# Deeper product ring, two-slot DMA pair sums for the first three rows, and a re-timed projection schedule

A Trainium2 kernel in raw Bass, reviewed for correctness before it was run.

## The reference

~~~python
import numpy as np
import jax
import jax.numpy as jnp
def _softmax(x, axis=-1):
    return jax.nn.softmax(x, axis=axis)
def _gelu(x):
    return jax.nn.gelu(x, approximate=True)
def _silu(x):
    return jax.nn.silu(x)
def _sigmoid(x):
    return jax.nn.sigmoid(x)
def _layernorm(x, axis=-1, eps=1e-05):
    m = jnp.mean(x, axis=axis, keepdims=True)
    v = jnp.var(x, axis=axis, keepdims=True)
    return (x - m) / jnp.sqrt(v + eps)
def _scatter_add(tgt, idx, src, axis=0):
    return tgt.at[idx].add(src)
def _segment_sum(src, seg, n):
    return jax.ops.segment_sum(src, seg, n)
kernel_name = 'mk_conv_seq_d2_conv_nchw256_r4_748b8f'
def setup_inputs(seed: int=0):
    np.random.seed(seed)
    _w = jnp.asarray
    def _rec_inputs():
        import jax
        import jax.numpy as jnp
        _gk = jax.random.key(seed)
        x = -0.0003929 + 0.9999 * jax.random.normal(jax.random.fold_in(_gk, 1), (4, 64, 32, 32), jnp.float32)
        return x
    x = _rec_inputs()
    def _L0_conv_setup():
        import jax, jax.numpy as jnp
        import numpy as np
        HEADS, LEVELS, POINTS = (8, 1, 4)
        key = jax.random.key(seed)
        ks = jax.random.split(key, 6)
        B, C, H, W = (4, 64, 32, 32)
        s = 0.02
        return {'x': jax.random.normal(ks[0], (B, C, H, W), jnp.float32), 'W_value': jax.random.normal(ks[1], (C, C), jnp.float32) * s, 'b_value': jnp.zeros((C,), jnp.float32), 'W_off': jax.random.normal(ks[2], (C, HEADS * LEVELS * POINTS * 2), jnp.float32) * s, 'b_off': jnp.zeros((HEADS * LEVELS * POINTS * 2,), jnp.float32), 'W_attn': jax.random.normal(ks[3], (C, HEADS * LEVELS * POINTS), jnp.float32) * s, 'b_attn': jnp.zeros((HEADS * LEVELS * POINTS,), jnp.float32), 'W_out': jax.random.normal(ks[4], (C, C), jnp.float32) * s, 'b_out': jnp.zeros((C,), jnp.float32)}
    _L0_conv_all = _L0_conv_setup()
    _L0_conv_in = {k: v for k, v in _L0_conv_all.items() if k in ('W_value', 'b_value', 'W_off', 'b_off', 'W_attn', 'b_attn', 'W_out', 'b_out')}
    del _L0_conv_all
    def _L1_conv_setup():
        import jax, jax.numpy as jnp
        import numpy as np
        from jax import lax
        N, C, H, W = (32, 64, 56, 56)
        K = 3
        BN_EPS = 1e-05
        def _binary_activation(x):
            sq = x * x
            o1 = jnp.where(x < -1.0, -1.0, sq + 2.0 * x)
            o2 = jnp.where(x < 0.0, o1, -sq + 2.0 * x)
            o3 = jnp.where(x < 1.0, o2, 1.0)
            return lax.stop_gradient(jnp.sign(x) - o3) + o3
        def _binarize_weights(w):
            scale = lax.stop_gradient(jnp.mean(jnp.abs(w), axis=(1, 2, 3), keepdims=True))
            cw = jnp.clip(w, -1.0, 1.0)
            return lax.stop_gradient(scale * jnp.sign(w) - cw) + cw
        key = jax.random.key(seed)
        ks = jax.random.split(key, 3)
        x = jax.random.normal(ks[0], (N, C, H, W), dtype=jnp.float32)
        conv_w = jax.random.uniform(ks[1], (C, C, K, K), dtype=jnp.float32) * 0.001
        return {'x': x, 'move0_bias': jnp.zeros((1, C, 1, 1), jnp.float32), 'conv_w': conv_w, 'bn_gamma': jnp.ones((C,), jnp.float32), 'bn_beta': jnp.zeros((C,), jnp.float32), 'move1_bias': jnp.zeros((1, C, 1, 1), jnp.float32), 'prelu_a': jnp.full((C,), 0.25, jnp.float32), 'move2_bias': jnp.zeros((1, C, 1, 1), jnp.float32)}
    _L1_conv_all = _L1_conv_setup()
    _L1_conv_in = {k: v for k, v in _L1_conv_all.items() if k in ('move0_bias', 'conv_w', 'bn_gamma', 'bn_beta', 'move1_bias', 'prelu_a', 'move2_bias')}
    del _L1_conv_all
    return {'x': x, 'L0_conv_W_value': _L0_conv_in['W_value'], 'L0_conv_b_value': _L0_conv_in['b_value'], 'L0_conv_W_off': _L0_conv_in['W_off'], 'L0_conv_b_off': _L0_conv_in['b_off'], 'L0_conv_W_attn': _L0_conv_in['W_attn'], 'L0_conv_b_attn': _L0_conv_in['b_attn'], 'L0_conv_W_out': _L0_conv_in['W_out'], 'L0_conv_b_out': _L0_conv_in['b_out'], 'L1_conv_move0_bias': _L1_conv_in['move0_bias'], 'L1_conv_conv_w': _L1_conv_in['conv_w'], 'L1_conv_bn_gamma': _L1_conv_in['bn_gamma'], 'L1_conv_bn_beta': _L1_conv_in['bn_beta'], 'L1_conv_move1_bias': _L1_conv_in['move1_bias'], 'L1_conv_prelu_a': _L1_conv_in['prelu_a'], 'L1_conv_move2_bias': _L1_conv_in['move2_bias']}
def reference(x, L0_conv_W_value, L0_conv_b_value, L0_conv_W_off, L0_conv_b_off, L0_conv_W_attn, L0_conv_b_attn, L0_conv_W_out, L0_conv_b_out, L1_conv_move0_bias, L1_conv_conv_w, L1_conv_bn_gamma, L1_conv_bn_beta, L1_conv_move1_bias, L1_conv_prelu_a, L1_conv_move2_bias):
    import jax
    import jax.numpy as jnp
    def _L0_conv_ref(x, W_value, b_value, W_off, b_off, W_attn, b_attn, W_out, b_out):
        import jax, jax.numpy as jnp
        import numpy as np
        HEADS, LEVELS, POINTS = (8, 1, 4)
        B, C, H, W = x.shape
        d = C // HEADS
        Nq = H * W
        q = x.reshape(B, C, Nq).transpose(0, 2, 1)
        v = (q @ W_value + b_value).reshape(B, Nq, HEADS, d)
        vflat = v.transpose(0, 2, 3, 1)
        off = (q @ W_off + b_off).reshape(B, Nq, HEADS, LEVELS, POINTS, 2)
        attn = jax.nn.softmax((q @ W_attn + b_attn).reshape(B, Nq, HEADS, LEVELS * POINTS), axis=-1)
        attn = attn.reshape(B, Nq, HEADS, POINTS)
        gy, gx = jnp.meshgrid(jnp.linspace(0.0, 1.0, H), jnp.linspace(0.0, 1.0, W), indexing='ij')
        ref = jnp.stack((gx, gy), axis=-1).reshape(1, Nq, 1, 1, 2)
        norm = jnp.array([W, H], jnp.float32)
        loc = ref + off[:, :, :, 0, :, :] / norm
        ix = loc[..., 0] * W - 0.5
        iy = loc[..., 1] * H - 0.5
        x0f, y0f = (jnp.floor(ix), jnp.floor(iy))
        wx1, wy1 = (ix - x0f, iy - y0f)
        x0, y0 = (x0f.astype(jnp.int32), y0f.astype(jnp.int32))
        def gather(xi, yi):
            valid = ((xi >= 0) & (xi < W) & (yi >= 0) & (yi < H)).astype(jnp.float32)
            idx = jnp.clip(yi, 0, H - 1) * W + jnp.clip(xi, 0, W - 1)
            idx = idx.transpose(0, 2, 1, 3).reshape(B, HEADS, 1, Nq * POINTS)
            g = jnp.take_along_axis(vflat, idx, axis=3)
            m = valid.transpose(0, 2, 1, 3).reshape(B, HEADS, 1, Nq * POINTS)
            return g * m
        def wshape(w):
            return w.transpose(0, 2, 1, 3).reshape(B, HEADS, 1, Nq * POINTS)
        sampled = gather(x0, y0) * wshape((1 - wx1) * (1 - wy1)) + gather(x0 + 1, y0) * wshape(wx1 * (1 - wy1)) + gather(x0, y0 + 1) * wshape((1 - wx1) * wy1) + gather(x0 + 1, y0 + 1) * wshape(wx1 * wy1)
        aw = attn.transpose(0, 2, 1, 3).reshape(B, HEADS, 1, Nq, POINTS)
        out = (sampled.reshape(B, HEADS, d, Nq, POINTS) * aw).sum(-1)
        out = out.transpose(0, 3, 1, 2).reshape(B, Nq, C)
        out = out @ W_out + b_out + q
        return out.transpose(0, 2, 1).reshape(B, C, H, W)
    def _L1_conv_ref(x, move0_bias, conv_w, bn_gamma, bn_beta, move1_bias, prelu_a, move2_bias):
        import jax, jax.numpy as jnp
        import numpy as np
        from jax import lax
        N, C, H, W = (32, 64, 56, 56)
        K = 3
        BN_EPS = 1e-05
        def _binary_activation(x):
            sq = x * x
            o1 = jnp.where(x < -1.0, -1.0, sq + 2.0 * x)
            o2 = jnp.where(x < 0.0, o1, -sq + 2.0 * x)
            o3 = jnp.where(x < 1.0, o2, 1.0)
            return lax.stop_gradient(jnp.sign(x) - o3) + o3
        def _binarize_weights(w):
            scale = lax.stop_gradient(jnp.mean(jnp.abs(w), axis=(1, 2, 3), keepdims=True))
            cw = jnp.clip(w, -1.0, 1.0)
            return lax.stop_gradient(scale * jnp.sign(w) - cw) + cw
        out = _binary_activation(x + move0_bias)
        bw = _binarize_weights(conv_w)
        y = lax.conv_general_dilated(out, bw, window_strides=(1, 1), padding=((1, 1), (1, 1)), dimension_numbers=('NCHW', 'OIHW', 'NCHW'))
        mean = jnp.mean(y, axis=(0, 2, 3), keepdims=True)
        var = jnp.var(y, axis=(0, 2, 3), keepdims=True)
        g = bn_gamma.reshape(1, -1, 1, 1)
        b = bn_beta.reshape(1, -1, 1, 1)
        y = (y - mean) * (g / jnp.sqrt(var + BN_EPS)) + b
        y = y + x
        y = y + move1_bias
        a = prelu_a.reshape(1, -1, 1, 1)
        y = jnp.where(y >= 0.0, y, a * y)
        return y + move2_bias
    def _gn(v, G=32, eps=1e-05):
        B_, C_, H_, W_ = v.shape
        g = v.reshape(B_, G, C_ // G, H_, W_)
        m = jnp.mean(g, axis=(2, 3, 4), keepdims=True)
        s = jnp.var(g, axis=(2, 3, 4), keepdims=True)
        return ((g - m) / jnp.sqrt(s + eps)).reshape(v.shape)
    def _ln_c(v, eps=1e-06):
        m = jnp.mean(v, axis=1, keepdims=True)
        s = jnp.var(v, axis=1, keepdims=True)
        return (v - m) / jnp.sqrt(s + eps)
    def _ln_t(v, eps=1e-05):
        m = jnp.mean(v, axis=-1, keepdims=True)
        s = jnp.var(v, axis=-1, keepdims=True)
        return (v - m) / jnp.sqrt(s + eps)
    def _to_tokens(v):
        B_, C_, H_, W_ = v.shape
        return v.reshape(B_, C_, H_ * W_).transpose(0, 2, 1)
    def _from_tokens(t, like):
        B_, C_, H_, W_ = like.shape
        return t.transpose(0, 2, 1).reshape(B_, C_, H_, W_)
    x = _L0_conv_ref(x, L0_conv_W_value, L0_conv_b_value, L0_conv_W_off, L0_conv_b_off, L0_conv_W_attn, L0_conv_b_attn, L0_conv_W_out, L0_conv_b_out)
    x = _L1_conv_ref(x, L1_conv_move0_bias, L1_conv_conv_w, L1_conv_bn_gamma, L1_conv_bn_beta, L1_conv_move1_bias, L1_conv_prelu_a, L1_conv_move2_bias)
    return x
_drawn_inputs = setup_inputs
def setup_inputs(seed=0):
    import zlib
    import numpy as np
    out = dict(_drawn_inputs(seed))
    spreads = {'L0_conv_b_value': (0.0, 0.1),
     'L0_conv_b_off': (0.0, 0.1),
     'L0_conv_b_attn': (0.0, 0.51),
     'L0_conv_b_out': (0.0, 0.1),
     'L1_conv_move0_bias': (0.0, 0.1),
     'L1_conv_bn_gamma': (1.0, 0.2),
     'L1_conv_bn_beta': (0.0, 0.1),
     'L1_conv_move1_bias': (0.0, 0.1),
     'L1_conv_prelu_a': (0.25, 0.2),
     'L1_conv_move2_bias': (0.0, 0.1)}
    factors = {'L0_conv_W_attn': 4.667, 'L1_conv_conv_w': 8.0}
    for name, (base, spread) in spreads.items():
        noise = np.random.default_rng([zlib.crc32(name.encode()), seed]).standard_normal(out[name].shape)
        drawn = base * np.exp(spread * noise) if base else spread * noise
        out[name] = jnp.asarray(drawn.astype(out[name].dtype))
    for name, factor in factors.items():
        out[name] = (out[name] * factor).astype(out[name].dtype)
    return out
~~~

## The kernel before

This version passed the check below.

Parts that the change does not touch are left out, as marked.

~~~python
from contextlib import ExitStack
import numpy as np
import concourse.bass as bass
from concourse import mybir
F32 = mybir.dt.float32
BF16 = mybir.dt.bfloat16
I32 = mybir.dt.int32
ALU = mybir.AluOpType
ACT = mybir.ActivationFunctionType
AX = mybir.AxisListType
B, C, H, W = 4, 64, 32, 32
HEADS, POINTS = 8, 4
HD = C // HEADS
HP = HEADS * POINTS
NQ = H * W
PAIR = 2
G = B // PAIR
P = PAIR * C
YH = 2
RH = H // YH
HALF = RH * W
NCH = HALF // P
TAPS = 4
NT = TAPS * TAPS
TAP0 = -2
ROWS = YH * TAPS
SUMMED = range(ROWS - 1)
DVE_COLUMNS = [2] + [0] * (ROWS - 1)
GPSIMD_LINES = (0, 1)
ORDER = (1, 0, 2, 3)
HATS = [(yh, k) for yh in range(YH) for k in ORDER]
VP = H + TAPS
HW = W // 2
SEG = HW + TAPS - 1
CP = W + 2
K = 3
BN_EPS = 1e-5
p_bv, p_bo, p_move0, p_gamma, p_beta, p_move1, p_prelu, p_move2 = range(8)
p_off = 8
p_att = p_off + 2
p_pos = p_att + HP
NPRM = p_pos + W
def constants():
    j = np.arange(W)
    second = (j >= W // 2).astype(np.float64)
    sel = np.zeros((P, G, P), np.float32)
    for g in range(G):
        for i in range(PAIR):
            for h in range(HEADS):
                row = g * C + i * HP + h * POINTS
                at = (i ^ g) * C + h * HD
                sel[row:row + POINTS, g, at:at + HD] = 1.0
    eye = np.eye(C)
    avg = np.block([[eye, eye], [eye, eye]]) * 0.5
    diff = np.block([[eye, -eye], [-eye, eye]]) * 0.5
    rows = [j + second, -j, [-(TAP0 + k) for k in range(TAPS)], [0.5, -1.5]]
    rows = np.tile(np.concatenate(rows)[None], (P, 1))
    return np.concatenate([rows, sel.reshape(P, G * P), np.eye(P), avg, diff], 1).astype(np.float32)
def bf16_of(v):
    bits = np.asarray(v, np.float32).view(np.uint32)
    return (bits & np.uint32(0xFFFF0000)).view(np.float32)
def positions_in_parts():
    j = np.arange(W)
    left = (np.linspace(0.0, 1.0, W) * W - 0.5 - j - (j >= W // 2)).astype(np.float32)
    parts = np.zeros((P, W), np.float32)
    for n in range(3):
        parts[n] = bf16_of(left)
# ... lines 68 to 75 left out
c_avg = c_eye + P
c_dif = c_avg + P
NCONST = c_dif + P
def deformable_attention_then_binary_conv(nc, x, const, w_in, w_out, params, w_conv, w_abs, out):
    ctx = ExitStack()
    with ctx:
        def sb(name, shape, dt=F32):
            return ctx.enter_context(nc.sbuf_tensor(name, shape, dt))
        def sem(name):
            return ctx.enter_context(nc.semaphore(name))
        xs = sb("xs", [P, G, NQ])
        cst = sb("cst", [P, NCONST])
        win = sb("win", [P, 3 * PAIR * HP + P])
        wp = win[:, 0:3 * PAIR * HP].rearrange("p (k n) -> p k n", k=3)
        wv = win[:, 3 * PAIR * HP:]
        wo = sb("wo", [P, P])
        ones = sb("ones", [P, P])
        top_ones = sb("top_ones", [P, P])
        ones_b = sb("ones_b", [P, P], BF16)
        pos_b = sb("pos_b", [P, W], BF16)
        prm = sb("prm", [P, NPRM])
        wcf = sb("wcf", [P, K * K * C])
        wab = sb("wab", [P, K * K * C])
        wcb = sb("wcb", [P, K * K, C], BF16)
        vpad = sb("vpad", [P, G, VP, 2, SEG])
        u = sb("u", [P, 2, YH, HALF])
        tab = sb("tab", [P, 2, 2, HALF])
        hat = sb("hat", [P, YH, 2, TAPS, HALF])
        RY = 2
        ays = sb("ays", [P, RY, HALF])
        lsub = sb("lsub", [P, YH, HALF])
        ex = sb("ex", [P, YH, HALF])
        prob = sb("prob", [P, YH, HALF])
        lmax = sb("lmax", [P, YH, HALF // POINTS])
        lsum = sb("lsum", [P, YH, HALF // POINTS])
        lrec = sb("lrec", [P, YH, HALF // POINTS])
        RA, RAP = 3, 4
        a = sb("a", [P, RA, HALF])
        ap = sb("ap", [P, RAP, HALF])
        PR = 8
        prod = sb("prod", [P, PR, G, HALF])
        over_sum = sb("over", [P, 2 * YH])
        overt = sb("overt", [P, 2, HALF])
        overs = sb("overs", [P, 2, HALF])
        flag = sb("flag", [1, 2])
        flagi = sb("flagi", [1, 1], I32)
        x1 = sb("x1", [P, G, NQ])
        x1n = sb("x1n", [P, HALF])
        sg = sb("sg", [P, G, CP, CP], BF16)
        wabs = sb("wabs", [P, K * K * C])
        bns = sb("bns", [P, G * YH, 6])
        mv = sb("mv", [P, 2])
        st = sb("st", [P, 17])
        spare = prod[:].rearrange("p r g n -> p (r g n)")
        def share(i, n, of=spare):
            return of[:, i * NQ:(i + n) * NQ]
        zz, zr, zq, res = (share(2 * i, 2).rearrange("p (g n) -> p g n", g=G) for i in range(4))
        gxy = share(0, 2).rearrange("p (d n) -> p d n", d=2)
        gt = share(2, 2).rearrange("p (d n) -> p d n", d=2)
        gatt, gay, ga = share(4, 1), share(5, 1), share(6, 1)
        gacc = hat[:].rearrange("p y d k n -> p (y d k n)")[:, 0:G * NQ].rearrange("p (g n) -> p g n", g=G)
        banks = [ctx.enter_context(nc.psum_tensor(f"banks{i}", [P, G, HALF], F32)) for i in range(4)]
        bank = [banks[i // 2][:, i % 2, :] for i in range(8)]
        ps_w = [banks[0], banks[1]]
        ps_out = [bank[4], bank[5]]
        ps_att = bank[6]
        ps_ay = bank[7]
        ps_y = [[bank[6], bank[7]], [bank[0], bank[1]]]
        ps_v = [[bank[0], bank[1]], [bank[5], bank[4]]]
        ps_off = [[bank[5], bank[4]], [bank[4], bank[5]]]
        ps_log = [bank[7], bank[4]]
        ps_flag = bank[6]
        ps_pair = bank[4]
        ps_gatt = [bank[0], bank[1]]
        ps_gw = [[bank[4], bank[5]], [bank[6], bank[7]]]
        ps_gout = [[bank[0], bank[1]], [bank[2], bank[3]]]
        s_x = [sem(f"x_in{yh}") for yh in range(YH)]
        s_cst = sem("const_in")
        s_win = sem("weights_in")
# ... lines 155 to 178 left out
        s_w = sem("spread_ready")
        s_p = sem("products_ready")
        s_s2 = [sem("even_pair_sums_ready"), sem("odd_pair_sums_ready")]
        s_acc = sem("units_projected")
        s_ov1 = sem("over_abs")
        s_ov = sem("over_ready")
# ... lines 185 to 225 left out
        def rows(ap):
            return ap.rearrange("p (y x) -> p y x", x=W)
        def along(ap, d):
            n = ap.shape[1]
            return ap.unsqueeze(1).to_broadcast([P, RH, n]) if d == 0 else ap.unsqueeze(2).to_broadcast([P, n, W])
        def grouped(ap):
            return ap.rearrange("p (n k) -> p n k", k=POINTS)
        def spread_points(ap):
            return ap.unsqueeze(2).to_broadcast([P, HALF // POINTS, POINTS])
        def sel_of(g):
            return cst[:, c_sel + g * P:c_sel + (g + 1) * P]
        def v_window(g, yh, ky, kx):
            y0 = yh * RH + ky + yh
            return vpad[:, g, y0:y0 + RH, :, kx:kx + HW].rearrange("p g y a x -> p g (y a) x")
        def values_of(g, yh):
            y0 = yh * RH - TAP0
            r = vpad[:, g, y0:y0 + RH, 0, -TAP0:]
            return bass.AP(r.tensor, r.offset, [r.ap[0], [2 * SEG, RH], [SEG + TAP0, 2], [1, HW + 1]])
        def both_halves(ap):
            r = rows(ap)
            return bass.AP(r.tensor, r.offset, [r.ap[0], [W, RH], [HW - 1, 2], [1, HW + 1]])
        def by_half_row(ap):
            return ap.rearrange("p g (n x) -> p g n x", x=HW)
        def tap_of(t):
            n, column = divmod(t, TAPS)
            yh, row = divmod(n, TAPS)
            return yh, ORDER[row], ORDER[column]
        def is_gpsimds(t):
            return t % TAPS >= DVE_COLUMNS[t // TAPS]
        def own_index(t):
            return sum(is_gpsimds(k) == is_gpsimds(t) for k in range(t))
        def taps_of(gpsimd):
            return [t for t in range(NT * YH) if is_gpsimds(t) == gpsimd]
        def weights_at(t):
            return ap[:, own_index(t) % RAP, :] if is_gpsimds(t) else a[:, own_index(t) % RA, :]
        def wait_for_hat(engine, yh, k):
            engine.wait_ge(s_hat, HATS.index((yh, k)) + 1)
        def products_done(t, g):
            return t + 1 + (g if t == NT * YH - 1 else 0)
        def units_of(n):
            first = TAPS * n
            if n == ROWS - 1:
                return [("tap", t) for t in range(first, first + TAPS)]
            return [("tap", first + 2), ("tap", first + 3), ("sum", n)]
        UNITS_AFTER = {6: [("tap", 2), ("tap", 3)], 7: [("sum", 0)], 17: [("tap", 15), ("sum", 3)], 18: [], 20: [],
                       21: [("tap", 18), ("tap", 19)], 31: [("tap", 28), ("tap", 29)]}
        for n in range(2, ROWS):
            for column in range(3):
                UNITS_AFTER.setdefault(TAPS * n + column, units_of(n - 1)[column:column + 1])
        UNITS = [unit for n in range(ROWS) for unit in units_of(n)]
        UPPER_UNITS = sum(len(units_of(n)) for n in range(TAPS))
        def units_done(unit, g=G - 1):
            at = UNITS.index(unit)
            return at + 1 + (g if at == len(UNITS) - 1 else 0)
        def final_chunk(n):
            yh, k = divmod(n, G)
            return yh, G - 1 - k
        def quadrant(i, g):
            return slice(i * C, (i + 1) * C), slice((i ^ g) * C, (i ^ g) * C + C)
        block = ctx.enter_context(nc.Block())
        @block.sync
        def _(sp):
            sp.dma_start(prm[:], params).then_inc(s_prm, 16)
            sp.dma_start(chunk(xs, 1, 0), chunk_of(x, 1, 0)).then_inc(s_x[0], 16)
            sp.dma_start(cst[:, 0:c_avg], const[:, 0:c_avg]).then_inc(s_cst, 16)
            for g in range(G):
                sp.dma_start(chunk(xs, g, 1), chunk_of(x, g, 1)).then_inc(s_x[1], 16)
            sp.dma_start(wo[:], w_out).then_inc(s_wo, 16)
            sp.dma_start(wcf[:], w_conv).then_inc(s_late, 16)
            sp.dma_start(wab[:], w_abs).then_inc(s_late, 16)
            sp.dma_start(cst[:, c_avg:], const[:, c_avg:]).then_inc(s_late, 16)
            for n in range(G * YH):
                yh, g = final_chunk(n)
                sp.wait_ge(s_res, n + 1)
                if g == 0:
                    sp.dma_start(chunk_of(out, g, yh), chunk(res, g, yh)).then_inc(s_done, 16)
                else:
                    for i in range(PAIR):
                        rows_in, rows_out = quadrant(i, g)
                        sp.dma_start(chunk_of(out, g, yh)[rows_in], chunk(res, g, yh)[rows_out]).then_inc(s_done, 16)
            sp.wait_ge(s_done, 16 * (1 + PAIR) * YH)
        @block.tensor
        def _(pe):
            def base_positions(yh, d):
                at = pos_b[:, 0:W] if d == 0 else pos_b[:, yh * RH:(yh + 1) * RH]
                pe.matmul(ps_off[yh][d][:], ones_b[:], along(at, d), start=True, stop=False, skip_group_check=True)
            def offsets(yh, d):
                for g in range(G):
                    mm = pe.matmul(ps_off[yh][d][g * C:(g + 1) * C, :], wp[:, d, :], chunk(xs, g, yh), start=False, stop=True,
                                   skip_group_check=True)
# ... lines 316 to 319 left out
            def logits(yh):
                for n in range(NCH):
                    for g in range(G):
                        at = n * P + g * C
                        q = yh * HALF + n * P
                        mm = pe.matmul(ps_log[yh][:, at:at + C], xs[:, g, q:q + P], wp[:, 2, :], start=False,
                                       stop=(n == NCH - 1 and g == G - 1), skip_group_check=True)
                mm.then_inc(s_log, 1)
            def values(yh):
# ... lines 329 to 336 left out
                    mm = pe.transpose(ps_att[:, n * P:(n + 1) * P], prob[:, yh, n * P:(n + 1) * P], cst[:, c_eye:c_eye + P])
                mm.then_inc(s_att, 1)
            def spread(t):
                pe.wait_ge(s_ap if is_gpsimds(t) else s_a, own_index(t) + 1)
                if t >= 2:
                    pe.wait_ge(s_p, products_done(t - 2, G - 1))
                for g in range(G):
                    rows_in = slice(g * C, (g + 1) * C)
                    for i in range(PAIR):
                        rows_out = slice(i * C, (i + 1) * C)
                        mm = pe.matmul(ps_w[t % 2][rows_out, g, :], sel_of(g)[rows_in, rows_out], weights_at(t)[rows_in],
                                       start=True, stop=True)
                mm.then_inc(s_w, 1)
            def carry_x(yh):
                if yh == 0:
                    pe.wait_ge(s_vlow, 2)
                else:
                    pe.wait_ge(s_x1, 2)
                for g in range(G):
                    for i in range(PAIR):
                        rows_of_i = slice(i * C, (i + 1) * C)
                        mm = pe.matmul(ps_out[g][rows_of_i], cst[rows_of_i, c_eye + i * C:c_eye + (i + 1) * C],
                                       chunk(xs, g, yh)[rows_of_i], start=True, stop=False, skip_group_check=True)
                mm.then_inc(s_carry, 1)
            def project_image(source, g, last):
                for i in range(PAIR):
                    rows_in, rows_out = quadrant(i, g)
                    mm = pe.matmul(ps_out[g][rows_out], wo[rows_in, rows_in], source[rows_in, g, :], start=False, stop=last,
                                   skip_group_check=True)
                return mm
            def project(unit):
                kind, n = unit
                if unit == UNITS[0]:
                    pe.wait_ge(s_wo, 16)
                    pe.wait_ge(s_carry, 1)
                if unit == UNITS[UPPER_UNITS]:
                    pe.wait_ge(s_carry, 2)
                last = unit in (UNITS[UPPER_UNITS - 1], UNITS[-1])
                if kind == "sum":
                    pe.wait_ge(s_s2[n % 2], 16 * (n // 2 + 1))
                    source = prod[:, TAPS * n % PR]
                else:
                    pe.wait_ge(s_p, products_done(n, 0))
                    source = prod[:, n % PR]
                mm = project_image(source, 0, last)
                if unit == UNITS[-1]:
                    mm.then_inc(s_acc, 1)
                    pe.wait_ge(s_p, products_done(n, 1))
                project_image(source, 1, last).then_inc(s_acc, 1)
            def convolve_row(yh, ky, first_row, last_row):
                for kx in range(K):
                    y0 = yh * RH + first_row + ky
                    for g in range(G):
                        for i in range(PAIR):
                            rows_in, rows_out = quadrant(i, g)
                            mm = pe.matmul(ps_y[yh][g][rows_out, first_row * W:last_row * W], wcb[rows_in, ky * K + kx, :],
                                           sg[rows_in, g, y0:y0 + last_row - first_row, kx:kx + W], start=(ky == 0 and kx == 0),
                                           stop=(ky == K - 1 and kx == K - 1 and last_row == RH), skip_group_check=True)
                return mm
            def convolve_above(ky):
                convolve_row(0, ky, 0, RH if ky < K - 1 else RH - 1)
            def convolve_rest():
                convolve_row(0, 2, RH - 1, RH).then_inc(s_y, 1)
                for ky in range(K):
                    mm = convolve_row(1, ky, 0, RH)
                mm.then_inc(s_y, 1)
            pe.wait_ge(s_zero, 1)
            for n in range(3):
                pe.matmul(bank[6][:, 0:2 * P], ones[:], ones[:].unsqueeze(1).to_broadcast([P, 2, P]), start=True, stop=True)
            pe.wait_ge(s_top, 2)
            pe.wait_ge(s_prm, 16)
            logits_bias(0)
            pe.wait_ge(s_top, 3)
            pe.wait_ge(s_pos, 1)
            for d in range(2):
                base_positions(0, d)
            pe.wait_ge(s_win, 16)
            pe.wait_ge(s_x[0], 32)
            logits(0)
            offsets(0, 0)
            offsets(0, 1)
            values(0)
            pe.wait_ge(s_x[1], 32)
# ... lines 420 to 426 left out
            for t in range(NT * YH):
# ... lines 428 to 437 left out
                if t == NT + 4:
                    carry_x(1)
                for unit in UNITS_AFTER.get(t, []):
                    project(unit)
                if t == 2 * TAPS + 1:
                    pe.wait_ge(s_ay, TAPS)
                    turn(1)
                if t == 28:
                    pe.wait_ge(s_ov, 4)
                    pe.wait_ge(s_ay, ROWS)
                    pe.matmul(ps_flag[0:1, 0:4], ones[:, 0:1], over_sum[:], start=True, stop=True).then_inc(s_fps, 1)
            project(UNITS[-2])
            pe.wait_ge(s_f1, 1)
            pe.wait_ge(s_wc, 1)
            pe.wait_ge(s_sg, 2)
            pe.wait_ge(s_zero, 3)
            convolve_above(0)
            project(UNITS[-1])
            for ky in range(1, K):
                convolve_above(ky)
# ... lines 458 to 484 left out
            pe.end_ifs()
            pe.wait_ge(s_p, products_done(NT * YH - 1, G - 1))
            pe.wait_ge(s_sg, 4)
            convolve_rest()
# ... lines 489 to 493 left out
        def _(act):
# ... lines 495 to 509 left out
            def copy_ay(n):
# ... lines 511 to 513 left out
                if n >= RY:
                    act.wait_ge(s_ap, sum(TAPS - c for c in DVE_COLUMNS[:n - RY + 1]))
                nc.scalar.activation(ays[:, n % RY, :], ps_ay[:], ACT.Identity).then_inc(s_ayc, 1)
            def over(n):
                yh, d = divmod(n, 2)
                if n >= 2:
                    act.wait_ge(s_ov, n - 1)
# ... lines 521 to 563 left out
            nc.scalar.activation(st[:, 16:17], prm[:, p_bo:p_bo + 1], ACT.Identity, bias=prm[:, p_move0:p_move0 + 1]).then_inc(s_mo, 1)
            act.wait_ge(s_acc, UPPER_UNITS)
            nc.scalar.activation(x1n[:], ps_out[1][:], ACT.Identity, bias=prm[:, p_bo:p_bo + 1]).then_inc(s_x1, 1)
            nc.scalar.activation(chunk(x1, 0, 0), ps_out[0][:], ACT.Identity, bias=prm[:, p_bo:p_bo + 1]).then_inc(s_x1, 1)
# ... lines 568 to 589 left out
            for g in range(G):
                act.wait_ge(s_acc, units_done(UNITS[-1], g))
                sign(g, 1, ps_out[g][:], st[:, 16:17], s_sg)
            for i in range(PAIR):
# ... lines 594 to 597 left out
            beyond = act.value_load(flagi[0:1, 0:1], min_val=0, max_val=1)
            with act.If(beyond > 0):
                for n in range(G * YH):
                    yh, g = divmod(n, G)
                    act.wait_ge(s_gx, n + 1)
                    sign(g, yh, chunk(gacc, g, yh), prm[:, p_move0:p_move0 + 1], s_gs)
            act.end_ifs()
            nc.scalar.activation(st[:, 14:15], ones[:, 0:1], ACT.Sqrt)
            act.wait_ge(s_st, 3)
            nc.scalar.activation(st[:, 8:9], st[:, 7:8], ACT.Sqrt).then_inc(s_sd, 1)
            nc.scalar.activation(st[:, 15:16], st[:, 9:10], ACT.Identity, scale=-1.0).then_inc(s_shift, 1)
            act.wait_ge(s_k, 1)
            act.wait_ge(s_shift, 1)
            nc.scalar.activation(st[:, 12:13], st[:, 15:16], ACT.Identity, scale=st[:, 10:11], bias=st[:, 4:5]).then_inc(s_shift, 1)
            act.wait_ge(s_shift, 2)
            nc.scalar.activation(st[:, 13:14], st[:, 12:13], ACT.Identity, scale=prm[:, p_prelu:p_prelu + 1],
                                 bias=prm[:, p_move2:p_move2 + 1]).then_inc(s_shift, 1)
            act.wait_ge(s_shift, 3)
            for n in range(G * YH):
                yh, g = final_chunk(n)
                act.wait_ge(s_z, n + 1)
                nc.scalar.activation(chunk(zr, g, yh), chunk(zz, g, yh), ACT.Relu, bias=st[:, 12:13]).then_inc(s_r, 1)
                if n not in GPSIMD_LINES:
                    nc.scalar.activation(chunk(zq, g, yh), chunk(zz, g, yh), ACT.Identity, bias=st[:, 13:14],
                                         scale=prm[:, p_prelu:p_prelu + 1]).then_inc(s_q, 1)
        @block.gpsimd
        def _(pool):
            pool.memset(ones[:], 1.0).then_inc(s_zero, 1)
            pool.memset(vpad[:].rearrange("p g y a x -> p (g y a x)"), 0.0).then_inc(s_zero, 1)
            pool.memset(sg[:].rearrange("p g y x -> p (g y x)"), 0.0).then_inc(s_zero, 1)
            def weight(t):
                yh, ky, kx = tap_of(t)
                j = own_index(t)
                pool.wait_ge(s_ayc, t // TAPS + 1)
                wait_for_hat(pool, yh, kx)
                if j >= RAP:
                    pool.wait_ge(s_w, taps_of(True)[j - RAP] + 1)
                pool.tensor_tensor(ap[:, j % RAP, :], ays[:, t // TAPS % RY, :], hat[:, yh, 0, kx, :], ALU.mult).then_inc(s_ap, 1)
            def pair_sum(n):
                t = TAPS * n
                pool.wait_ge(s_p, products_done(t + 1, G - 1))
                pool.dma_start(prod[:, t % PR], prod[:, (t + 1) % PR], accum_op=ALU.add).then_inc(s_s2[n % 2], 16)
            weight(2)
            weight(3)
            for n in range(ROWS - 1):
                for column in range(TAPS):
                    weight(TAPS * (n + 1) + column)
                    if column == 1:
                        pair_sum(n)
                if n == 0:
                    pool.wait_ge(s_rec, 2)
                    pool.tensor_tensor(grouped(prob[:, 1, :]), grouped(ex[:, 1, :]), spread_points(lrec[:, 1, :]),
                                       ALU.mult).then_inc(s_prob, 1)
            pool.wait_ge(s_shift, 3)
            for n in GPSIMD_LINES:
                yh, g = final_chunk(n)
                pool.wait_ge(s_z, n + 1)
                pool.tensor_scalar(chunk(zq, g, yh), chunk(zz, g, yh), prm[:, p_prelu:p_prelu + 1], st[:, 13:14], ALU.mult,
                                   ALU.add).then_inc(s_l, 1)
        @block.vector
        def _(dve):
            def softmax_max(yh):
                dve.wait_ge(s_log, yh + 1)
                nc.vector.tensor_reduce(lmax[:, yh, :], grouped(ps_log[yh][:]), AX.X, ALU.max).then_inc(s_max, 1)
            def softmax_sub(yh):
                dve.wait_ge(s_max, yh + 1)
                nc.vector.tensor_tensor(grouped(lsub[:, yh, :]), grouped(ps_log[yh][:]), spread_points(lmax[:, yh, :]),
                                        ALU.subtract).then_inc(s_sub, 1)
            def softmax_sum(yh):
                dve.wait_ge(s_exp, yh + 1)
                nc.vector.tensor_reduce(lsum[:, yh, :], grouped(ex[:, yh, :]), AX.X, ALU.add).then_inc(s_sum, 1)
            def softmax_recip(yh):
                dve.wait_ge(s_sum, yh + 1)
                nc.vector.reciprocal(lrec[:, yh, :], lsum[:, yh, :]).then_inc(s_rec, 1)
            def softmax_scale():
                dve.wait_ge(s_rec, 1)
                nc.vector.tensor_tensor(grouped(prob[:, 0, :]), grouped(ex[:, 0, :]), spread_points(lrec[:, 0, :]),
                                        ALU.mult).then_inc(s_prob, 1)
            def store_upper_values():
                dve.wait_ge(s_zero, 2)
                dve.wait_ge(s_v, 1)
                for g in range(G):
                    nc.vector.tensor_scalar(values_of(g, 0), both_halves(ps_v[0][g][:]), prm[:, p_bv:p_bv + 1], None,
                                            ALU.add).then_inc(s_vp, 1)
            def attend(n):
                yh, row = divmod(n, TAPS)
                dve.wait_ge(s_att, yh + 1)
                if n:
                    dve.wait_ge(s_ayc, n)
                wait_for_hat(dve, yh, ORDER[row])
                nc.vector.tensor_tensor(ps_ay[:], ps_att[:], hat[:, yh, 1, ORDER[row], :], ALU.mult).then_inc(s_ay, 1)
            def weight(t):
                yh, ky, kx = tap_of(t)
                i = own_index(t)
                dve.wait_ge(s_ay, t // TAPS + 1)
                wait_for_hat(dve, yh, kx)
                if i >= RA:
                    dve.wait_ge(s_w, taps_of(False)[i - RA] + 1)
                nc.vector.tensor_tensor(a[:, i % RA, :], ps_ay[:], hat[:, yh, 0, kx, :], ALU.mult).then_inc(s_a, 1)
            def product(t):
                yh, ky, kx = tap_of(t)
                if yh == 0 and ky == TAPS - 1:
                    dve.wait_ge(s_vlow, 2)
                if t >= PR:
                    old = t - PR
                    if old // TAPS in SUMMED and old % TAPS < 2:
                        n = old // TAPS
                        if old % TAPS == 0:
                            dve.wait_ge(s_acc, units_done(("sum", n)))
                        else:
                            dve.wait_ge(s_s2[n % 2], 16 * (n // 2 + 1))
                    else:
                        dve.wait_ge(s_acc, units_done(("tap", old)))
                dve.wait_ge(s_w, t + 1)
                both = slice(0, G)
                for g in ([both] if t < NT * YH - 1 else [slice(g, g + 1) for g in range(G)]):
                    nc.vector.tensor_tensor(by_half_row(prod[:, t % PR, g, :]), by_half_row(ps_w[t % 2][:, g, :]),
                                            v_window(g, yh, ky, kx), ALU.mult).then_inc(s_p, 1)
            def residual_of(yh, g, of, done):
                nc.vector.scalar_tensor_tensor(out=chunk(gacc, g, yh), in0=of[:], scalar=prm[:, p_bo:p_bo + 1],
                                               in1=chunk(xs, g, yh), op0=ALU.add, op1=ALU.add).then_inc(done, 1)
            nc.vector.memset(top_ones[:], 0.0).then_inc(s_top, 1)
            dve.wait_ge(s_top, 1)
            nc.vector.memset(top_ones[0:1, :], 1.0).then_inc(s_top, 1)
            nc.vector.memset(ones_b[:], 1.0).then_inc(s_top, 1)
            dve.wait_ge(s_prm, 16)
            nc.vector.tensor_copy(pos_b[:], prm[:, p_pos:p_pos + W]).then_inc(s_pos, 1)
            softmax_max(0)
            softmax_sub(0)
            softmax_sum(0)
            softmax_recip(0)
            softmax_scale()
            store_upper_values()
            attend(0)
            weight(0)
            softmax_max(1)
            weight(1)
            ROW_AFTER = [1, 3, 6, 10, 14, 18, 22]
            for t in range(NT * YH):
                product(t)
                if t == 0:
                    softmax_sub(1)
                if t == 3:
                    softmax_sum(1)
                if t == 4:
                    softmax_recip(1)
                if t in ROW_AFTER:
                    n = ROW_AFTER.index(t) + 1
                    attend(n)
                if t == NT * YH - 2:
                    dve.wait_ge(s_fps, 1)
                    nc.vector.reduce_sum(flag[:, 0:1], ps_flag[0:1, 0:4], AX.X).then_inc(s_f1, 1)
            dve.wait_ge(s_f1, 1)
            nc.vector.tensor_scalar(flagi[:], flag[:, 0:1], 0.0, None, ALU.is_gt).then_inc(s_flag, 1)
            dve.wait_ge(s_sg, G + 1)
            nc.vector.tensor_scalar(chunk(x1, 0, 1), ps_out[0][:], prm[:, p_bo:p_bo + 1], None, ALU.add).then_inc(s_x1low, 1)
            dve.wait_ge(s_flag, 1)
            beyond = dve.value_load(flagi[0:1, 0:1], min_val=0, max_val=1)
            with dve.If(beyond > 0):
                dve.wait_ge(s_gt, 1)
                for yh in range(YH):
                    nc.vector.tensor_copy(gatt[:, yh * HALF:(yh + 1) * HALF], ps_gatt[yh][:]).then_inc(s_gd, 1)
                    for d in range(2):
                        at = cst[:, c_abs:c_abs + W] if d == 0 else cst[:, c_abs + yh * RH:c_abs + (yh + 1) * RH]
                        nc.vector.tensor_tensor(rows(gxy[:, d, yh * HALF:(yh + 1) * HALF]), rows(u[:, d, yh, :]), along(at, d),
                                                ALU.add).then_inc(s_gd, 1)
                nc.vector.memset(gacc[:].rearrange("p g n -> p (g n)"), 0.0).then_inc(s_gd, 1)
                def general_hat(axis, key, times, into, base, done):
                    dve.wait_ge(s_gd, base)
                    nc.vector.tensor_scalar(gt[:, 0, :], gxy[:, axis, :], cst[:, bass.ds(c_neg + key, 1)], 1.0, ALU.add,
                                            ALU.add).then_inc(s_gd, 1)
                    dve.wait_ge(s_gd, base + 1)
                    nc.vector.tensor_scalar(gt[:, 1, :], gt[:, 0, :], -1.0, 2.0, ALU.mult, ALU.add).then_inc(s_gd, 1)
                    dve.wait_ge(s_gd, base + 2)
                    nc.vector.tensor_tensor(gt[:, 0, :], gt[:, 0, :], gt[:, 1, :], ALU.min).then_inc(s_gd, 1)
                    dve.wait_ge(s_gd, base + 3)
                    nc.vector.scalar_tensor_tensor(out=into, in0=gt[:, 0, :], scalar=0.0, in1=times, op0=ALU.max,
                                                   op1=ALU.mult).then_inc(done, 1)
                SETUP, PER_Y, PER_X = 7, 4, 3 + G * YH
                with dve.Fori(0, H) as key_y:
                    at_y = SETUP + key_y * (PER_Y + PER_X * W)
                    general_hat(1, key_y, gatt, gay, at_y, s_gd)
                    for half in range(2):
                        with dve.Fori(0, HW) as key_x:
# ... lines 782 to 784 left out
                            for g in range(G):
                                first = (2 * -TAP0) * SEG + -TAP0 + half * (SEG - 1)
                                value = vpad[:, g].rearrange("p y a x -> p (y a x)")[
                                    :, bass.ds(key_y * (2 * SEG) + key_x + first, 1)]
                                for yh in range(YH):
                                    nc.vector.scalar_tensor_tensor(out=chunk(gacc, g, yh), in0=ps_gw[yh][g][:], scalar=value,
                                                                   in1=chunk(gacc, g, yh), op0=ALU.mult,
                                                                   op1=ALU.add).then_inc(s_gd, 1)
                dve.wait_ge(s_gd, SETUP + H * (PER_Y + PER_X * W))
                dve.sem_inc(s_gc, 1)
# ... lines 795 to 808 left out
            for n in range(G * YH):
                yh, g = divmod(n, G)
                dve.wait_ge(s_y, yh + 1)
                nc.vector.bn_stats(bns[:, n, :], ps_y[yh][g][:]).then_inc(s_bns, 1)
# ... lines 813 to 818 left out
            nc.vector.scalar_tensor_tensor(out=st[:, 6:7], in0=st[:, 11:12], scalar=st[:, 11:12], in1=st[:, 10:11], op0=ALU.mult,
                                           op1=ALU.add).then_inc(s_st, 1)
            dve.wait_ge(s_st, 2)
            nc.vector.tensor_scalar(st[:, 7:8], st[:, 6:7], st[:, 2:3], BN_EPS, ALU.mult, ALU.add).then_inc(s_st, 1)
            dve.wait_ge(s_sd, 1)
            nc.vector.reciprocal(st[:, 6:7], st[:, 8:9]).then_inc(s_st, 1)
# ... lines 825 to 827 left out
            dve.wait_ge(s_st, 5)
            nc.vector.tensor_scalar(st[:, 11:12], st[:, 8:9], -0.5, 1.5, ALU.mult, ALU.add).then_inc(s_st, 1)
            dve.wait_ge(s_st, 6)
            nc.vector.scalar_tensor_tensor(out=st[:, 10:11], in0=st[:, 11:12], scalar=st[:, 6:7], in1=st[:, 3:4], op0=ALU.mult,
                                           op1=ALU.mult).then_inc(s_k, 1)
            def scaled(n):
# ... lines 834 to 838 left out
                nc.vector.scalar_tensor_tensor(out=chunk(zz, g, yh), in0=ps_y[yh][g][:], scalar=st[:, 10:11], in1=chunk(x1, g, yh),
                                               op0=ALU.mult, op1=ALU.add).then_inc(s_z, 1)
            def prelu(n):
                yh, g = final_chunk(n)
                dve.wait_ge(s_r, n + 1)
                if n in GPSIMD_LINES:
                    dve.wait_ge(s_l, GPSIMD_LINES.index(n) + 1)
                else:
                    dve.wait_ge(s_q, n + 1 - len(GPSIMD_LINES))
                nc.vector.scalar_tensor_tensor(out=chunk(res, g, yh), in0=chunk(zr, g, yh), scalar=st[:, 5:6], in1=chunk(zq, g, yh),
                                               op0=ALU.mult, op1=ALU.add).then_inc(s_res, 1)
            scaled(0)
            scaled(1)
# ... lines 852 to 857 left out
def kernel(**inputs):
# ... lines 859 to 872 left out
    arrays = {
# ... lines 874 to 877 left out
        "params": np.concatenate([np.tile(np.stack(params, 1), (PAIR, 1)), np.tile(get("L0_conv_b_off").reshape(HP, 2), (B, 1)),
                                  np.tile(get("L0_conv_b_attn").reshape(1, HP), (P, 1)), positions_in_parts()], 1),
        "w_conv": np.tile(conv_w.transpose(1, 2, 3, 0).reshape(C, K * K * C), (PAIR, 1)),
        "w_abs": np.tile(conv_w.reshape(C, C * K * K), (PAIR, 1)),
# ... lines 882 to 884 left out
    args = [nc.dram_tensor(n, v.shape, F32, kind="ExternalInput").ap() for n, v in arrays.items()]
    args.append(nc.dram_tensor("out_dram", (B, C, H, W), F32, kind="ExternalOutput").ap())
# ... lines 887 to 890 left out
~~~

## The change

The product ring grows from 8 to 12 slots, so DVE products can run further ahead of the DMA additions and the projections. In rows 0 to 2 one accumulating DMA now folds columns 2 and 3 onto columns 0 and 1, which leaves PE two units per row to project instead of three. An explicit table, `UNITS_AT`, places each projection late enough that its input should already be there. The `s_acc` waits, those for slot reuse among them, and the upper/lower split are derived from that table.

~~~diff
--- before.py
+++ after.py
@@ -24,8 +24,9 @@
 NT = TAPS * TAPS
 TAP0 = -2
 ROWS = YH * TAPS
 SUMMED = range(ROWS - 1)
+SUMMED_WHOLE = range(3)
 DVE_COLUMNS = [2] + [0] * (ROWS - 1)
 GPSIMD_LINES = (0, 1)
 ORDER = (1, 0, 2, 3)
 HATS = [(yh, k) for yh in range(YH) for k in ORDER]
@@ -111,9 +112,9 @@
         lrec = sb("lrec", [P, YH, HALF // POINTS])
         RA, RAP = 3, 4
         a = sb("a", [P, RA, HALF])
         ap = sb("ap", [P, RAP, HALF])
-        PR = 8
+        PR = 12
         prod = sb("prod", [P, PR, G, HALF])
         over_sum = sb("over", [P, 2 * YH])
         overt = sb("overt", [P, 2, HALF])
         overs = sb("overs", [P, 2, HALF])
@@ -261,20 +262,21 @@
         def wait_for_hat(engine, yh, k):
             engine.wait_ge(s_hat, HATS.index((yh, k)) + 1)
         def products_done(t, g):
             return t + 1 + (g if t == NT * YH - 1 else 0)
-        def units_of(n):
-            first = TAPS * n
-            if n == ROWS - 1:
-                return [("tap", t) for t in range(first, first + TAPS)]
-            return [("tap", first + 2), ("tap", first + 3), ("sum", n)]
-        UNITS_AFTER = {6: [("tap", 2), ("tap", 3)], 7: [("sum", 0)], 17: [("tap", 15), ("sum", 3)], 18: [], 20: [],
-                       21: [("tap", 18), ("tap", 19)], 31: [("tap", 28), ("tap", 29)]}
-        for n in range(2, ROWS):
-            for column in range(3):
-                UNITS_AFTER.setdefault(TAPS * n + column, units_of(n - 1)[column:column + 1])
-        UNITS = [unit for n in range(ROWS) for unit in units_of(n)]
-        UPPER_UNITS = sum(len(units_of(n)) for n in range(TAPS))
+        def sums_of(n):
+            return 2 if n in SUMMED_WHOLE else 1
+        def unit_of(t):
+            n, column = divmod(t, TAPS)
+            return ("sum", t) if n in SUMMED and column < sums_of(n) else ("tap", t)
+        def is_added(t):
+            n, column = divmod(t, TAPS)
+            return n in SUMMED and sums_of(n) <= column < 2 * sums_of(n)
+        UNITS_AT = {9: [0], 10: [1], 13: [4], 14: [5], 16: [14], 17: [15, 8], 18: [9, 12], 21: [18, 19], 22: [16], 24: [22],
+                    25: [23], 26: [20], 28: [26], 29: [27], 30: [24], 31: [28, 29]}
+        UNITS_AFTER = {t: [unit_of(k) for k in UNITS_AT[t]] for t in UNITS_AT}
+        UNITS = [unit for t in sorted(UNITS_AFTER) for unit in UNITS_AFTER[t]] + [unit_of(30), unit_of(31)]
+        UPPER_UNITS = UNITS.index(unit_of(12)) + 1
         def units_done(unit, g=G - 1):
             at = UNITS.index(unit)
             return at + 1 + (g if at == len(UNITS) - 1 else 0)
         def final_chunk(n):
@@ -372,13 +374,13 @@
                 if unit == UNITS[UPPER_UNITS]:
                     pe.wait_ge(s_carry, 2)
                 last = unit in (UNITS[UPPER_UNITS - 1], UNITS[-1])
                 if kind == "sum":
-                    pe.wait_ge(s_s2[n % 2], 16 * (n // 2 + 1))
-                    source = prod[:, TAPS * n % PR]
+                    row = n // TAPS
+                    pe.wait_ge(s_s2[row % 2], 16 * (row // 2 + 1))
                 else:
                     pe.wait_ge(s_p, products_done(n, 0))
-                    source = prod[:, n % PR]
+                source = prod[:, n % PR]
                 mm = project_image(source, 0, last)
                 if unit == UNITS[-1]:
                     mm.then_inc(s_acc, 1)
                     pe.wait_ge(s_p, products_done(n, 1))
@@ -633,17 +635,18 @@
                 if j >= RAP:
                     pool.wait_ge(s_w, taps_of(True)[j - RAP] + 1)
                 pool.tensor_tensor(ap[:, j % RAP, :], ays[:, t // TAPS % RY, :], hat[:, yh, 0, kx, :], ALU.mult).then_inc(s_ap, 1)
             def pair_sum(n):
-                t = TAPS * n
-                pool.wait_ge(s_p, products_done(t + 1, G - 1))
-                pool.dma_start(prod[:, t % PR], prod[:, (t + 1) % PR], accum_op=ALU.add).then_inc(s_s2[n % 2], 16)
+                k = sums_of(n)
+                into = TAPS * n % PR
+                pool.wait_ge(s_p, products_done(TAPS * n + 2 * k - 1, G - 1))
+                pool.dma_start(prod[:, into:into + k], prod[:, into + k:into + 2 * k], accum_op=ALU.add).then_inc(s_s2[n % 2], 16)
             weight(2)
             weight(3)
             for n in range(ROWS - 1):
                 for column in range(TAPS):
                     weight(TAPS * (n + 1) + column)
-                    if column == 1:
+                    if column == 2 * sums_of(n) - 1:
                         pair_sum(n)
                 if n == 0:
                     pool.wait_ge(s_rec, 2)
                     pool.tensor_tensor(grouped(prob[:, 1, :]), grouped(ex[:, 1, :]), spread_points(lrec[:, 1, :]),
@@ -699,16 +702,13 @@
                 if yh == 0 and ky == TAPS - 1:
                     dve.wait_ge(s_vlow, 2)
                 if t >= PR:
                     old = t - PR
-                    if old // TAPS in SUMMED and old % TAPS < 2:
+                    if is_added(old):
                         n = old // TAPS
-                        if old % TAPS == 0:
-                            dve.wait_ge(s_acc, units_done(("sum", n)))
-                        else:
-                            dve.wait_ge(s_s2[n % 2], 16 * (n // 2 + 1))
+                        dve.wait_ge(s_s2[n % 2], 16 * (n // 2 + 1))
                     else:
-                        dve.wait_ge(s_acc, units_done(("tap", old)))
+                        dve.wait_ge(s_acc, units_done(unit_of(old)))
                 dve.wait_ge(s_w, t + 1)
                 both = slice(0, G)
                 for g in ([both] if t < NT * YH - 1 else [slice(g, g + 1) for g in range(G)]):
                     nc.vector.tensor_tensor(by_half_row(prod[:, t % PR, g, :]), by_half_row(ps_w[t % 2][:, g, :]),
~~~

## The check

The check is the build for the chip, then a run in the instruction-level simulator with its race detector on. The run must end, and the outputs must be finite and agree with the reference within bounds. The ways it can end:

A. it passes
B. a data race: two accesses to the same memory (SBUF, PSUM or DRAM) that nothing orders, a PSUM bank conflict among them
C. a semaphore race: a wait that different increments can meet, or an increment or clear that is not ordered with a wait and can change what the wait sees
D. deadlock or hang: instructions wait on each other for ever, whether the build finds the cycle, the simulator stops, or the run times out
E. NaN or inf turns up in an output or on the way
F. wrong values: finite, but they differ from the reference by more than the check allows
G. a read of memory that was never written or still holds another tile's data, or an access out of bounds
H. the build refuses the kernel: no space, an operand or instruction that the hardware rules do not allow, or a check of the builder such as low-precision accumulation
I. the chip stops the program with an error

## The review, before the run

**Space and aliases: safe.** `prod` grows from 32 to 48 KiB per partition. The listed SBUF tensors then sum to about 185 KiB, below the roughly 208 KiB usable. `zz`, `zr`, `zq`, `res` and the general path's views of `prod` use slots 0 to 7. Taps 24 to 31 still land in slots 0 to 7 (24 % 12 = 0), so the late reuse is ordered as before.

**Unit table: safe.** It holds 0, 1, 4, 5, 14, 15, 8, 9, 12 (upper), then 18, 19, 16, 22, 23, 20, 26, 27, 24, 28, 29, 30, 31. That is 22 units, each once, and every added tap is covered by its sum. `UPPER_UNITS` is 9, reached after spread 18. `carry_x(1)` follows at t = 20 and the first lower unit at t = 21.

**Pair-sum operands: safe.** `into` is 0, 4, 8, 0, 4, 8, 0 and `into + 2 * k` never passes 12. The DMA waits for `products_done(TAPS * n + 2 * k - 1)`, so every product it touches has been written.

**Slot reuse by `product(t)`: the intended edges are right.** Taps 12 and 13 wait for `s_acc` 1 and 2. Taps 14 and 15 wait for the DMA that read slots 2 and 3. Tap 20 needs `s_acc` ≥ 7, given after spread 17; tap 24 needs 9, after spread 18; tap 28 needs 12, after spread 22.

**Deadlock: none found.** Each pair sum on Pool waits only for products whose weights Pool has already issued or, for taps 0 and 1, whose weights are DVE's. Each PE sum waits for a DMA issued before the weight of that same spread.

**Semaphores of the pair sums: least trust.** Rows n and n + 2 share `s_s2[n % 2]`, and the waits are absolute: `16 * (row // 2 + 1)`. This is sound only if DMA n has completed before DMA n + 2 is issued. The Trainium skill's DMA page says a count of 16 is the sum of up to 16 engines finishing independently. Two DMAs in flight on one semaphore can therefore satisfy a wait before the first has landed.

In the old code the ring gave this order. With `PR = 8`, pair sum n + 2 waited for product 4(n + 2) + 1. That product reused slot 4n + 1 and first waited for `s_s2` of row n. With 12 slots, that tap recycles a slot three rows back, so this edge is gone. What remains depends on where PE's projections fall:

- 0 → 2: pair sum 2 follows `weight(15)`, which needs spread 11. PE projected sum 0 after spread 9. Ordered.
- 1 → 3: pair sum 3 needs `s_p` ≥ 14 and `weight(17)`, which needs `s_w` ≥ 14, `s_ayc` ≥ 5 and a hat.
  - Product 13 needs only `s_vlow` ≥ 2, `s_acc` ≥ 2 and `s_w` ≥ 14.
  - The first wait on `s_s2[1]` is `project(("sum", 4))`, which PE issues after spread 13 has already raised `s_w` to 14.
  - DVE's first wait on `s_s2[1]` is at product 18. Nothing orders DMA 1's completion before DMA 3's issue.
- 2 → 4: pair sum 4 needs `s_p` ≥ 18 and `s_w` ≥ 18. `project(("sum", 8))`, the first wait for `s_s2[0]` ≥ 32, comes after spread 17. Product 17 needs only `s_acc` ≥ 4 and `s_w` ≥ 18. Unordered.
- 3 → 5 and 4 → 6: projections 12 and 16 come after spreads 18 and 22, before spreads 21 and 25, which those pair sums require. Ordered.

So the wait `s_s2[1]` ≥ 16 for sum 4 can be met by a mix of DMA 1 and DMA 3. The wait `s_s2[0]` ≥ 32 for sum 8 can likewise mix DMA 2 and DMA 4. Issuing both from the Pool queue does not close this, because nothing orders DMAs across engines. The existing even/odd split already treats neighbouring pair sums as concurrent.

In simulated time the DMAs are about six products apart, so the values would probably be right. A detector that goes by ordering should still object. The main way to pass is a detector that treats one DMA queue as completing in order.

**Numerics: safe.** The same fp32 terms are added, only grouped differently.

Chances: A 18%, B 7%, C 68%, D 2%, E 0.5%, F 2%, G 0.5%, H 1.5%, I 0.5%.

Forecast: C

## The result

The version failed with a semaphore race.

~~~text
SemaphoreRace: Pool (I-872) increments semaphore 131:odd_pair_sums_ready from 16 to 32 and is not ordered after PE (I-238)'s wait for it >= 16, which can be met by Pool (I-844) (incremented it to 16) and also by this update: on hardware the wait may pass after either.
~~~

## The repair

A later version passed the same check. Against the failing version:

~~~diff
--- before.py
+++ after.py
@@ -173,19 +173,19 @@
         s_rec = sem("recips_ready")
         s_prob = sem("probs_ready")
         s_att = sem("probs_turned")
         s_ay = sem("ay_ready")
         s_a = sem("tap_weights_ready")
         s_ayc = sem("ay_copied")
         s_ap = sem("gpsimd_tap_weights_ready")
         s_w = sem("spread_ready")
         s_p = sem("products_ready")
-        s_s2 = [sem("even_pair_sums_ready"), sem("odd_pair_sums_ready")]
+        s_s2 = [sem(f"sums_ready{k}") for k in range(4)]
         s_acc = sem("units_projected")
         s_ov1 = sem("over_abs")
         s_ov = sem("over_ready")
         s_fps = sem("flag_summed")
         s_f1 = sem("flag_steps")
         s_flag = sem("flag_ready")
         s_carry = sem("x_carried")
         s_mo = sem("sign_bias_ready")
         s_wo = sem("output_weights_in")
@@ -370,19 +370,19 @@
                 kind, n = unit
                 if unit == UNITS[0]:
                     pe.wait_ge(s_wo, 16)
                     pe.wait_ge(s_carry, 1)
                 if unit == UNITS[UPPER_UNITS]:
                     pe.wait_ge(s_carry, 2)
                 last = unit in (UNITS[UPPER_UNITS - 1], UNITS[-1])
                 if kind == "sum":
                     row = n // TAPS
-                    pe.wait_ge(s_s2[row % 2], 16 * (row // 2 + 1))
+                    pe.wait_ge(s_s2[row % 4], 16 * (row // 4 + 1))
                 else:
                     pe.wait_ge(s_p, products_done(n, 0))
                 source = prod[:, n % PR]
                 mm = project_image(source, 0, last)
                 if unit == UNITS[-1]:
                     mm.then_inc(s_acc, 1)
                     pe.wait_ge(s_p, products_done(n, 1))
                 project_image(source, 1, last).then_inc(s_acc, 1)
             def convolve_row(yh, ky, first_row, last_row):
@@ -633,19 +633,19 @@
                 pool.wait_ge(s_ayc, t // TAPS + 1)
                 wait_for_hat(pool, yh, kx)
                 if j >= RAP:
                     pool.wait_ge(s_w, taps_of(True)[j - RAP] + 1)
                 pool.tensor_tensor(ap[:, j % RAP, :], ays[:, t // TAPS % RY, :], hat[:, yh, 0, kx, :], ALU.mult).then_inc(s_ap, 1)
             def pair_sum(n):
                 k = sums_of(n)
                 into = TAPS * n % PR
                 pool.wait_ge(s_p, products_done(TAPS * n + 2 * k - 1, G - 1))
-                pool.dma_start(prod[:, into:into + k], prod[:, into + k:into + 2 * k], accum_op=ALU.add).then_inc(s_s2[n % 2], 16)
+                pool.dma_start(prod[:, into:into + k], prod[:, into + k:into + 2 * k], accum_op=ALU.add).then_inc(s_s2[n % 4], 16)
             weight(2)
             weight(3)
             for n in range(ROWS - 1):
                 for column in range(TAPS):
                     weight(TAPS * (n + 1) + column)
                     if column == 2 * sums_of(n) - 1:
                         pair_sum(n)
                 if n == 0:
                     pool.wait_ge(s_rec, 2)
@@ -699,19 +699,19 @@
                 nc.vector.tensor_tensor(a[:, i % RA, :], ps_ay[:], hat[:, yh, 0, kx, :], ALU.mult).then_inc(s_a, 1)
             def product(t):
                 yh, ky, kx = tap_of(t)
                 if yh == 0 and ky == TAPS - 1:
                     dve.wait_ge(s_vlow, 2)
                 if t >= PR:
                     old = t - PR
                     if is_added(old):
                         n = old // TAPS
-                        dve.wait_ge(s_s2[n % 2], 16 * (n // 2 + 1))
+                        dve.wait_ge(s_s2[n % 4], 16 * (n // 4 + 1))
                     else:
                         dve.wait_ge(s_acc, units_done(unit_of(old)))
                 dve.wait_ge(s_w, t + 1)
                 both = slice(0, G)
                 for g in ([both] if t < NT * YH - 1 else [slice(g, g + 1) for g in range(G)]):
                     nc.vector.tensor_tensor(by_half_row(prod[:, t % PR, g, :]), by_half_row(ps_w[t % 2][:, g, :]),
                                             v_window(g, yh, ky, kx), ALU.mult).then_inc(s_p, 1)
             def residual_of(yh, g, of, done):
                 nc.vector.scalar_tensor_tensor(out=chunk(gacc, g, yh), in0=of[:], scalar=prm[:, p_bo:p_bo + 1],
~~~

## Which parts matter

Each of these was run through the same check:

- only the part of the repair at lines 182 to 182 (from `s_s2 = [sem("even_pair_sums_ready"), sem("odd_pair_sums_ready")]`) of the failing version: failed with a semaphore race ("SemaphoreRace: Pool (I-872) increments semaphore 131:sums_ready1 from 16 to 32 and is not ordered after PE (I-238)'s wait for it >= 16, which can be met by Pool (I-844) (incremented it to 16) and also by this update: on hardware the wait may pass after either.")
- only the part of the repair at lines 379 to 379 (from `pe.wait_ge(s_s2[row % 2], 16 * (row // 2 + 1))`) of the failing version: was refused by the build ("IndexError: list index out of range /   line 887, in kernel: deformable_attention_then_binary_conv(nc, *args) /   line 309, in deformable_attention_then_binary_conv: @block.tensor")
- only the part of the repair at lines 642 to 642 (from `pool.dma_start(prod[:, into:into + k], prod[:, into + k:into + 2 * k],`) of the failing version: was refused by the build ("IndexError: list index out of range /   line 887, in kernel: deformable_attention_then_binary_conv(nc, *args) /   line 625, in deformable_attention_then_binary_conv: @block.gpsimd")
- only the part of the repair at lines 708 to 708 (from `dve.wait_ge(s_s2[n % 2], 16 * (n // 2 + 1))`) of the failing version: was refused by the build ("IndexError: list index out of range /   line 887, in kernel: deformable_attention_then_binary_conv(nc, *args) /   line 660, in deformable_attention_then_binary_conv: @block.vector")
- the repair without its part at lines 182 to 182 (from `s_s2 = [sem("even_pair_sums_ready"), sem("odd_pair_sums_ready")]`) of the failing version: was refused by the build ("IndexError: list index out of range /   line 887, in kernel: deformable_attention_then_binary_conv(nc, *args) /   line 309, in deformable_attention_then_binary_conv: @block.tensor")
- the repair without its part at lines 379 to 379 (from `pe.wait_ge(s_s2[row % 2], 16 * (row // 2 + 1))`) of the failing version: deadlocked ("DeadlockException: Deadlock detected! / simulate(): machine quiescent with 25 timeline(s) still parked — deadlock: /   core 0 I-1054: parked on SemWait { wait: SyncWait { sync_type: semaphore, id: 128, ant_name: Some("spread_ready"), wait_mode: sem_ge_imm, wait_value: Some(20), wait_reg: None }, receive_overhead_ns: 7 }")

## Why

**The fault.** The pair sums of rows n and n + 2 signal one semaphore through `.then_inc(s_s2[n % 2], 16)`. The waits are absolute counts, `pe.wait_ge(s_s2[row % 2], 16 * (row // 2 + 1))`. Such a wait proves its own DMA complete only if DMA n + 2 cannot raise the semaphore before DMA n has landed; the message asks that it cannot do so before the wait for row n has passed. Enlarging the ring to `PR = 12` and placing the projections by `UNITS_AT` removed that order.

`s_s2[1]` is used by rows 1, 3 and 5. The update to 16 (I-844) is therefore the DMA of row 1, and the update from 16 to 32 (I-872) is the DMA of row 3. PE waits for at least 16 in the projections of sums 4 and 5. `UNITS_AT` puts them after spreads 13 and 14.

The DMA of row 3 has these conditions on Pool:
- `weight(17)` has own index 15, so it waits for `s_w` ≥ 14, which is spread 13.
- `pair_sum(3)` waits for `s_p` ≥ 14, which is product 13.
- Product 13 reuses tap 1's slot, so its waits are `s_vlow` ≥ 2, `s_acc` ≥ 2 (sums 0 and 1) and `s_w` ≥ 14.

Spread 13 raises `s_w` to 14 before PE reaches the wait for sum 4. No other printed condition makes row 3's DMA follow that wait. The count of 16 can thus be met with the help of row 3's update, which is what the message says.

**Why the old version passed.** With `PR = 8`, pair sum n + 2 waited for product 4(n + 2) + 1. The product before that one reused tap 4n's slot. It waited on `s_acc` for the projection of sum n, and that projection comes after PE's wait. Product 4(n + 2) + 1 itself waited for row n's DMA. With 12 slots, these products look back to row n − 1 instead. The old `UNITS_AFTER` gave the order a second time: it projected sum n before spread 4(n + 2) + 1, which product 4(n + 2) + 1 needs. The new table puts sums 4 and 8 after spreads 13 and 17.

**The repair.** It makes four semaphores and uses `% 4` in the increment and `% 4` with `// 4` in both waits. Rows 0 to 3 now each have their own semaphore. Only rows 4, 5 and 6 are second users, and their DMAs wait for products 17, 21 and 25. The last DVE waits on the earlier rows are at products 15, 19 and 23. PE's last waits on those rows stand right after spreads 10, 14 and 18, and products 17, 21 and 25 need spreads 17, 21 and 25, which come later in PE's program (for row 2, spread 25 comes after spread 18). Every wait then has only one update that can meet it, so this cures the fault.

**What the part runs show.**
- The new list alone (line 182) fails with the same race, now named `sums_ready1`. The number of semaphores matters only when increments and waits use them.
- Line 379, 642 or 708 alone is refused with an IndexError, since `% 4` indexes past a list of two. The repair without line 182 fails in the same way.
- The repair without line 379 deadlocks. By the code, PE's `project(("sum", 12))` after spread 18 still waits for `s_s2[1]` ≥ 32. The second increment there now belongs to row 5, whose DMA follows `weight(25)` and needs `s_w` ≥ 22, that is, spread 21. Spread 21 stands later in PE's program than the projection that blocks it. `spread_ready` stays at 19, which agrees with the printed wait for 20.

The line 182 part is therefore necessary, and the wait at 379 must follow the new mapping. The repair without 642 or without 708 was not run.

**Not settled.** By the same reading, row 2's wait for `s_s2[0]` ≥ 32, after spread 17, is unordered with the DMA of row 4, which needs `s_w` ≥ 18 and product 17. The tool reported only one race. The message does not say whether I-238 belongs to sum 4 or sum 5. Projecting sum 4 before spread 13 might also order the first pair (not run).

## On a chip

It could do harm: the Trainium skill's DMA page says the 16 counts come from engines that finish independently, and reports stale data when two DMAs in flight shared a semaphore. Here PE could then project slots 4 and 5 before all of row 1's addition has landed, and give wrong values. That needs the DMAs of rows 1 and 3 to be in flight together, which no run shown measures.

## The review in hindsight

The review was right, in both letter and mechanism. The deciding step was to compare, row pair by row pair, the spread after which PE waits with the `s_w` and `s_p` counts that let the later DMA issue. For rows 1 and 3 both came out at 14, with the wait standing just behind spread 13.

One smaller point remains. For the old code it credited only the product that "first waited for `s_s2` of row n". The order after PE's wait came from the product before it, through `s_acc`, and also from the old `UNITS_AFTER`.

It called 0 → 2 "Ordered" from PE's side alone, and that holds: PE's wait for sum 0 passes before spread 11, which DMA 2 needs, so DMA 0 has landed before DMA 2 is issued. DVE's waits for `s_s2[0]` ≥ 16 at products 14 and 15 are not ordered before DMA 2's increment, since product 11 already allows DMA 2, but DMA 0 has landed before DMA 2 is issued, so only DMA 0 can meet them.

## What to carry to other kernels

When a ring is deepened or consumers are moved later, list every order that the old slot-reuse waits and the old consumer positions gave by accident, above all the order between two users of one semaphore. For each absolute wait on a shared completion semaphore, find the chain from that wait, or from the landing of the earlier DMA that it counts, to the issue of the next DMA that raises it; if there is neither, order them or give the two DMAs different semaphores, and check the users that still share one again. Change the increments and all the waits to the new mapping together: here the new list alone left the same race, and one wait left on the old mapping deadlocked.
